# A change to a kernel

A Trainium2 kernel in Tile for eight cores. Each change is traced through the code before it is run; then its result is given, and at the end why.

## The inputs

From the reference program:

~~~python
kernel_name = 'mk_vit_tower_d1_tok_img1024_r4_5c4c7e'
~~~

The reference program's inputs, by name, type and shape, before any split over the cores:

~~~text
x: bfloat16 [64, 3, 224, 224]
L0_tok_W: bfloat16 [768, 256]
L0_attn_Wq_down: bfloat16 [256, 1024]
L0_attn_Wk_down: bfloat16 [256, 1024]
L0_attn_Wv_down: bfloat16 [256, 1024]
L0_attn_Wq_up_c: bfloat16 [64, 8]
L0_attn_Wq_up_e: bfloat16 [64, 8]
L0_attn_Wk_up_c: bfloat16 [64, 8]
L0_attn_Wk_up_e: bfloat16 [64, 8]
L0_attn_Wv_up: bfloat16 [64, 16]
L0_attn_Wc: bfloat16 [256, 256]
L0_ffn_w1: bfloat16 [1024, 256]
L0_ffn_b1: bfloat16 [1024]
L0_ffn_w2: bfloat16 [256, 1024]
L0_ffn_b2: bfloat16 [256]
~~~

## The kernel

This version passes the check below.

~~~python
from contextlib import ExitStack
import numpy as np
import ml_dtypes
import concourse.bass as bass
from concourse import mybir
from concourse.replica_groups import get_cc_xor_peer_info
BF = mybir.dt.bfloat16
FH = mybir.dt.float16
F32 = mybir.dt.float32
ACTF = mybir.ActivationFunctionType
ALU = mybir.AluOpType
AX = mybir.AxisListType
T = 196
NI = 8
PAIR = 2 * T
NG = NI // 2
LAG = 7
NTOK = NI * T
TT = 112
EPS = 1e-5
SHIFT = 36.0
M_MAX = 3.0e4
L_HI = float(np.exp(80.0))
L_LO = float(np.exp(-74.0))
def input_shard_spec():
    return {"x": (("core_a", "core_b", "hbm"), None, None, None)}
def _constants():
    bf = ml_dtypes.bfloat16
    ident = np.eye(128, dtype=np.float32)
    q = np.arange(128)[:, None]
    k = np.arange(128)[None, :]
    mask = np.where(k > q, -1e30, 0.0).astype(np.float32)
    mask4 = np.tile(mask, (1, 4))
    sel = np.zeros((128, 4, 128), np.float32)
    for g in range(4):
        for t in range(4):
            sel[32 * g + t, t, :] = -1.0
    gm = np.zeros((128, 128), np.float32)
    for g in range(4):
        b = 32 * g
        for d in range(8):
            gm[b + d, b + d] = 1.0
            for src in (8, 16):
                for dst in (8, 16):
                    gm[b + src + d, b + dst + d] = 1.0
    ones = np.full((128, 128), 1.0 / 256, np.float32)
    cen = np.zeros((128, 2, 256), np.float32)
    for c in range(2):
        for p in range(128):
            cen[p, c, :] = -1.0 / 256
            cen[p, c, c * 128 + p] += 1.0
    gneg = np.zeros((128, 128), np.float32)
    for g in range(4):
        gneg[32 * g : 32 * g + 32, 32 * g + 24] = -0.5
    bfc = np.concatenate([ident, mask4, ones, cen.reshape(128, -1), gneg], axis=1).astype(bf)
    fhc = np.concatenate([sel.reshape(128, -1), gm, ident], axis=1).astype(np.float16)
    inv = 1.0 / 10000.0 ** (np.arange(0, 8, 2, dtype=np.float32) / 8)
    fr = np.arange(T, dtype=np.float32)[:, None] * inv[None, :]
    emb = np.concatenate([fr, fr], axis=-1).T
    slot = np.concatenate([np.ones((8, T)), np.cos(emb), np.sin(emb), np.zeros((8, T))], axis=0)
    row24 = (np.arange(128) % 32 == 24).astype(np.float32)[:, None]
    tab = np.concatenate([np.tile(np.tile(slot, (4, 1)), (1, 2)), row24], axis=1).astype(np.float32)
    return bfc, fhc, tab
def kernel(tc, ins, outs):
    nc = tc.nc
    out = outs[0]
    x = ins["x"]
    bfc_np, fhc_np, tab_np = _constants()
    fhc_d = nc.inline_tensor(fhc_np, name="fhc")
    bfc_d = nc.inline_tensor(bfc_np, name="bfc")
    tab_d = nc.inline_tensor(tab_np, name="ropetab")
    with (
        tc.tile_pool(name="const", bufs=1) as cp,
        tc.tile_pool(name="wk", bufs=2) as wk,
        tc.tile_pool(name="dram", bufs=1, space=bass.MemoryType.DRAM) as dp,
        tc.tile_pool(name="mm", bufs=4, space=bass.MemoryType.PSUM) as mm,
        tc.tile_pool(name="sps", bufs=2, space=bass.MemoryType.PSUM) as sps,
    ):
        su_cm = tc.tile_pool(name="setup", bufs=1)
        su = su_cm.__enter__()
        nc.scalar.preload_act_table_set("natural_log_exp_and_others")
        xs = []
        def load_x(g, engs):
            t = su.tile([96, 14, 224], BF, name="xs", bufs=2)
            for k in range(6):
                engs[k % len(engs)].dma_start(
                    out=t[16 * k : 16 * k + 16],
                    in_=x[2 * g + k // 3, k % 3].rearrange("(py i) w -> i py w", i=16),
                )
            xs.append(t)
        hsc = [dp.tile([96, 3136], BF, name=f"scr{g}") for g in range(NG)]
        xtok = []
        wd = {}
        def permute_x(g):
            xp = su.tile([96, 3136], BF, name="xp", bufs=2)
            xpv = xp[:].rearrange("p (j py px) -> p j py px", j=16, py=14)
            xsv = xs[g][:].rearrange("p py (px j) -> p j py px", j=16)
            if g == 0:
                nc.vector.tensor_copy(xpv[:, :, 0:9], xsv[:, :, 0:9])
                nc.scalar.copy(xpv[:, :, 9:14], xsv[:, :, 9:14])
            else:
                for j in range(0, 16, 8):
                    nc.vector.tensor_copy(xpv[:, j : j + 8], xsv[:, j : j + 8])
            nc.sync.dma_start(out=hsc[g][:], in_=xp[:])
            if g == 0:
                load_wd("v", nc.sync)
            t = su.tile([98, 4, 768], BF, name="xtok", bufs=2)
            nc.sync.dma_start(
                out=t[:], in_=hsc[g][:].rearrange("p f -> (p f)").rearrange("(a p f) -> p a f", a=4, f=768)
            )
            xtok.append(t)
        ET = mybir.EngineType
        order = ExitStack()
        order.enter_context(tc.manual_schedule(engines={ET.PE, ET.Activation, ET.DVE, ET.Pool, ET.SP}))
        load_x(0, (nc.sync, nc.scalar))
        bfc = cp.tile([128, bfc_np.shape[1]], BF, name="bfc")
        nc.scalar.dma_start(out=bfc[:], in_=bfc_d[:])
        ident = bfc[:, 0:128]
        mask4 = bfc[:, 128:640]
        ones = bfc[:, 640:768]
        cen = bfc[:, 768:1280].rearrange("p (c f) -> p c f", c=2)
        gneg = bfc[:, 1280:1408]
        us = su.tile([128, 48], BF, name="us")
        uo = 0
        uoff = {}
        for n in ("q_up_c", "q_up_e", "k_up_c", "k_up_e", "v_up"):
            w = ins[f"L0_attn_W{n}"]
            d = w.shape[1]
            uoff[n] = uo
            nc.gpsimd.dma_start(out=us[:, uo : uo + d], in_=w[:, :].unsqueeze(0).to_broadcast([2, 64, d]))
            uo += d
        def load_wd(n, eng):
            wd[n] = su.tile([128, 2, 1024], BF, name=f"wd{n}")
            eng.dma_start(out=wd[n][:], in_=ins[f"L0_attn_W{n}_down"].rearrange("(k p) h -> p k h", p=128))
        load_wd("q", nc.scalar)
        permute_x(0)
        load_wd("k", nc.scalar)
        wtok = cp.tile([128, 6, 256], BF, name="wtok")
        nc.scalar.dma_start(out=wtok[:], in_=ins["L0_tok_W"].rearrange("(k p) h -> p k h", p=128))
        fhc = cp.tile([128, fhc_np.shape[1]], FH, name="fhc")
        nc.scalar.dma_start(out=fhc[:], in_=fhc_d[:])
        sel = fhc[:, 0:512].rearrange("p (t k) -> p t k", t=4)
        gmat = fhc[:, 512:640]
        identh = fhc[:, 640:768]
        tabt = cp.tile([128, PAIR + 1], F32, name="tab")
        nc.scalar.dma_start(out=tabt[:], in_=tab_d[:])
        tab = tabt[:, 0:PAIR]
        kone = tabt[:, PAIR : PAIR + 1]
        load_x(1, (nc.sync,))
        wc = cp.tile([128, 2, 256], BF, name="wc")
        w1n = su.tile([128, 8, 256], BF, name="w1n")
        w2n = su.tile([128, 2, 1024], BF, name="w2n")
        b1b = cp.tile([128, 8], BF, name="b1b")
        b1 = cp.tile([128, 8], F32, name="b1")
        b2 = cp.tile([128, 256], BF, name="b2")
        def late_loads():
            load_x(2, (nc.sync,))
            permute_x(1)
            load_x(3, (nc.sync,))
            nc.sync.dma_start(out=wc[:], in_=ins["L0_attn_Wc"].rearrange("(k p) h -> p k h", p=128))
            nc.sync.dma_start(out=w1n[:], in_=ins["L0_ffn_w1"].rearrange("(k p) d -> p k d", p=128))
            nc.sync.dma_start(out=w2n[:], in_=ins["L0_ffn_w2"].rearrange("(k p) h -> p k h", p=128))
            with nc.allow_non_contiguous_dma(reason="small bias"):
                nc.sync.dma_start(out=b1b[:], in_=ins["L0_ffn_b1"].rearrange("(k p) -> p k", p=128))
            nc.sync.dma_start(out=b2[:], in_=ins["L0_ffn_b2"].rearrange("(o d) -> o d", o=1).to_broadcast([128, 256]))
        u = {}
        for n in "qk":
            ut = cp.tile([128, 64], BF, name=f"u{n}")
            nc.gpsimd.memset(ut[:], 0.0)
            c0, e0 = uoff[f"{n}_up_c"], uoff[f"{n}_up_e"]
            for hh in range(2):
                rows = slice(64 * hh, 64 * hh + 64)
                o = 32 * hh
                nc.gpsimd.tensor_copy(ut[rows, o : o + 8], us[rows, c0 : c0 + 8])
                nc.gpsimd.tensor_copy(ut[rows, o + 8 : o + 16], us[rows, e0 : e0 + 8])
                e = us[rows, e0 : e0 + 8].rearrange("p (i two) -> p i two", two=2)
                r = ut[rows, o + 16 : o + 24].rearrange("p (i two) -> p i two", two=2)
                nc.gpsimd.tensor_scalar(r[:, :, 0], e[:, :, 1], -1.0, None, ALU.mult)
                nc.gpsimd.tensor_copy(r[:, :, 1], e[:, :, 0])
            u[n] = ut
        ut = cp.tile([128, 32], BF, name="uv")
        nc.gpsimd.memset(ut[:], 0.0)
        for hh in range(2):
            rows = slice(64 * hh, 64 * hh + 64)
            nc.gpsimd.tensor_copy(ut[rows, 16 * hh : 16 * hh + 16], us[rows, uoff["v_up"] : uoff["v_up"] + 16])
        u["v"] = ut
        eps = cp.tile([128, 1], F32, name="eps")
        nc.gpsimd.memset(eps[:], EPS)
        nshift = cp.tile([128, 1], F32, name="nshift")
        nc.gpsimd.memset(nshift[:], -SHIFT)
        onec = cp.tile([128, 1], F32, name="onec")
        nc.gpsimd.memset(onec[:], 1.0)
        vaug = [cp.tile([128, 2, 16, 17], BF, name=f"vaug{i}") for i in range(NI)]
        for i in range(NI):
            nc.gpsimd.memset(vaug[i][:, :, :, 16], 1.0)
        rcall = cp.tile([128, NG, 2, 2, 16], F32, name="rcall")
        nc.gpsimd.memset(rcall[:], 1.0)
        qas = [cp.tile([128, 4, PAIR], FH, name=f"qa{g}") for g in range(NG)]
        kas = [cp.tile([128, 4, PAIR], FH, name=f"ka{g}") for g in range(NG)]
        hts = [cp.tile([128, 2, PAIR], BF, name=f"ht{g}") for g in range(NG)]
        h1t = cp.tile([128, 2, NTOK], BF, name="h1t")
        z2t = cp.tile([128, 2, NTOK], BF, name="z2t")
        wf = {}
        for n, width in (("q", 64), ("k", 64), ("v", 32)):
            wdt = su.tile([128, 8, 256], BF, name="wdt", bufs=2)
            for i in range(2):
                ps = mm.tile([128, 8, 128], BF, name="mmt", tag="mm")
                for j in range(8):
                    nc.tensor.transpose(ps[:, j, :], wd[n][:, i, j * 128 : (j + 1) * 128], ident)
                (nc.scalar.copy if i else nc.vector.tensor_copy)(wdt[:, :, i * 128 : (i + 1) * 128], ps[:])
            wf[n] = cp.tile([128, 2, 8 * width], FH, name=f"wf{n}")
            for i in range(2):
                ps = mm.tile([128, 512], F32, name="mmt", tag="mm")
                for j in range(8):
                    nc.tensor.matmul(
                        ps[:, j * width : (j + 1) * width],
                        wdt[:, j, i * 128 : (i + 1) * 128],
                        u[n][:],
                        start=True,
                        stop=True,
                    )
                nc.scalar.activation(
                    wf[n][:, i, :], ps[:, 0 : 8 * width], ACTF.Copy, scale=0.25 if n == "q" else 1.0
                )
        w1t = cp.tile([128, 2, 1024], BF, name="w1t")
        w2t = cp.tile([128, 8, 256], BF, name="w2t")
        alpha1 = cp.tile([128, 8], F32, name="alpha1")
        alpha2 = cp.tile([128, 2], F32, name="alpha2")
        def binarize():
            nc.gpsimd.tensor_copy(b1[:], b1b[:])
            nc.vector.tensor_reduce(alpha1[:], w1n[:], AX.X, ALU.add, apply_absolute_value=True)
            nc.vector.tensor_scalar(alpha1[:], alpha1[:], 1.0 / 256, None, ALU.mult)
            yield
            nc.vector.tensor_reduce(alpha2[:], w2n[:], AX.X, ALU.add, apply_absolute_value=True)
            nc.vector.tensor_scalar(alpha2[:], alpha2[:], 1.0 / 1024, None, ALU.mult)
            yield
            s1 = su.tile([128, 8, 256], BF, name="s1")
            s2 = su.tile([128, 2, 1024], BF, name="s2")
            for i in range(2):
                nc.scalar.activation(s1[:, 4 * i : 4 * i + 4], w1n[:, 4 * i : 4 * i + 4], ACTF.Sign)
                yield
                nc.scalar.activation(s2[:, i], w2n[:, i], ACTF.Sign)
                yield
            yield
            for i in range(2):
                nc.vector.tensor_scalar(s2[:, i, :], s2[:, i, :], alpha2[:, i : i + 1], None, ALU.mult)
            for i in range(2):
                yield
                ps = mm.tile([128, 8, 128], BF, name="mmt", tag="mm")
                for j in range(8):
                    nc.tensor.transpose(ps[:, j, :], s1[:, j, i * 128 : (i + 1) * 128], ident)
                nc.vector.tensor_copy(w1t[:, i, :], ps[:].rearrange("p j f -> p (j f)"))
                ps = mm.tile([128, 8, 128], BF, name="mmt", tag="mm")
                for j in range(8):
                    nc.tensor.transpose(ps[:, j, :], s2[:, i, j * 128 : (j + 1) * 128], ident)
                nc.vector.tensor_copy(w2t[:, :, i * 128 : (i + 1) * 128], ps[:])
        def layernorm(src, n, zdst, stage=False):
            hc = []
            sq = wk.tile([128, 2, PAIR], BF, name="sq", bufs=2)
            for m in range(2):
                ps = mm.tile([128, 512], F32, name="mmt", tag="mm")
                for c in range(2):
                    nc.tensor.matmul(
                        ps[:, 0:n], cen[:, c, m * 128 : (m + 1) * 128], src(c), start=(c == 0), stop=(c == 1)
                    )
                if stage:
                    c = wk.tile([128, PAIR], BF, name="hc", bufs=4)
                    nc.vector.tensor_copy(c[:, 0:n], ps[:, 0:n])
                    nc.vector.tensor_tensor(sq[:, m, 0:n], c[:, 0:n], c[:, 0:n], op=ALU.mult)
                    ps = c
                else:
                    nc.scalar.activation(sq[:, m, 0:n], ps[:, 0:n], ACTF.Square)
                hc.append(ps)
            yield
            var = mm.tile([128, 512], F32, name="mmt", tag="mm")
            for m in range(2):
                nc.tensor.matmul(var[:, 0:n], ones, sq[:, m, 0:n], start=(m == 0), stop=(m == 1))
            rstd = wk.tile([128, PAIR], F32, name="rstd", bufs=2)
            nc.scalar.activation(rstd[:, 0:n], var[:, 0:n], ACTF.Ln, bias=eps[:])
            nc.scalar.activation(rstd[:, 0:n], rstd[:, 0:n], ACTF.Exp, scale=-0.5)
            for m in range(2):
                nc.vector.tensor_tensor(zdst[:, m, 0:n], hc[m][:, 0:n], rstd[:, 0:n], op=ALU.mult)
        def front(g):
            qa, ka, ht = qas[g], kas[g], hts[g]
            xt = wk.tile([128, 6, PAIR], BF, name="xt", bufs=1)
            for fp in range(3):
                yield
                ps = mm.tile([128, 2, PAIR], BF, name="mmt", tag="mm")
                for f2 in range(2):
                    f = 2 * fp + f2
                    for a in range(4):
                        nc.tensor.transpose(
                            ps[:, f2, a * 98 : (a + 1) * 98],
                            xtok[g][:, a, f * 128 : (f + 1) * 128],
                            ident[0:98, 0:98],
                        )
                (nc.vector.tensor_copy if fp == 1 else nc.scalar.copy)(xt[:, 2 * fp : 2 * fp + 2, :], ps[:])
            for m in range(2):
                yield
                ps = mm.tile([128, 512], F32, name="mmt", tag="mm")
                for f in range(6):
                    nc.tensor.matmul(
                        ps[:, 0:PAIR], wtok[:, f, m * 128 : (m + 1) * 128], xt[:, f, :], start=(f == 0), stop=(f == 5)
                    )
                nc.scalar.copy(ht[:, m, :], ps[:, 0:PAIR])
            zt = wk.tile([128, 2, PAIR], FH, name="zt", bufs=2)
            yield
            yield from layernorm(lambda c: ht[:, c, :], PAIR, zt)
            kt = wk.tile([128, 4, PAIR], FH, name="kt", bufs=2)
            def kq(t):
                ps = sps.tile([128, 2, 512], F32, name="s", tag="s")
                for i, n in enumerate("kq"):
                    for c in range(2):
                        nc.tensor.matmul(
                            ps[:, i, 0:PAIR], wf[n][:, c, t * 128 : (t + 1) * 128], zt[:, c, :], start=(c == 0), stop=(c == 1)
                        )
                for i, dst in enumerate((kt, qa)):
                    nc.vector.tensor_tensor(dst[:, t, :], ps[:, i, 0:PAIR], tab, op=ALU.mult)
            prs = {}
            def gsum(t):
                ps = mm.tile([128, 512], F32, name="mmt", tag="mm")
                nc.tensor.matmul(ps[:, 0:PAIR], gmat, kt[:, t, :], start=True, stop=True)
                nc.scalar.activation(ka[:, t, :], ps[:, 0:PAIR], ACTF.Identity, bias=kone)
                tmp = wk.tile([128, PAIR], BF, name="tmp", bufs=2)
                prs[t] = wk.tile([128, PAIR], BF, name="pr", bufs=4)
                if t % 2:
                    nc.gpsimd.tensor_tensor(tmp[:], qa[:, t, :], ka[:, t, :], op=ALU.add)
                    nc.gpsimd.tensor_tensor(prs[t][:], tmp[:], qa[:, t, :], op=ALU.mult)
                else:
                    nc.vector.tensor_tensor(tmp[:], qa[:, t, :], ka[:, t, :], op=ALU.add)
                    nc.vector.tensor_tensor(prs[t][:], tmp[:], qa[:, t, :], op=ALU.mult)
            def mrow(t):
                ps = mm.tile([128, 512], F32, name="mmt", tag="mm")
                nc.tensor.matmul(ps[:, 0:PAIR], gneg, prs[t][:], start=True, stop=True)
                nc.vector.scalar_tensor_tensor(
                    qa[:, t, :], ps[:, 0:PAIR], -M_MAX, qa[:, t, :], op0=ALU.max, op1=ALU.add
                )
            def vproj(im):
                va = vaug[2 * g + im]
                o = im * T
                ps = mm.tile([128, 2, 256], F32, name="mmt", tag="mm")
                for kk, (k0, kn) in enumerate(((0, 128), (128, 68))):
                    for c in range(2):
                        nc.tensor.matmul(
                            ps[0:kn, kk, :], zt[:, c, o + k0 : o + k0 + kn], wf["v"][:, c, :], start=(c == 0), stop=(c == 1)
                        )
                    nc.scalar.copy(va[0:kn, kk, :, 0:16], ps[0:kn, kk, :].rearrange("p (h d) -> p h d", h=16))
            yield
            kq(0)
            yield
            kq(1)
            gsum(0)
            yield
            kq(2)
            gsum(1)
            yield
            kq(3)
            mrow(0)
            yield
            gsum(2)
            vproj(0)
            yield
            gsum(3)
            mrow(1)
            yield
            vproj(1)
            mrow(2)
            yield
            mrow(3)
            yield
        def row_max(g, im):
            qa, ka, o = qas[g], kas[g], im * T
            mr = wk.tile([128, 2, 4, 32], FH, name="mr", bufs=1)
            nc.gpsimd.memset(mr[:], 0.0)
            for gp in range(2):
                s = sps.tile([128, 2, 512], F32, name="s", tag="s")
                for a in range(2):
                    nc.tensor.matmul(s[:, a, :], ident, mask4, start=True, stop=False, skip_group_check=True)
                for t in range(4):
                    for a in range(2):
                        r = slice(32 * (2 * gp + a), 32 * (2 * gp + a) + 32)
                        nc.tensor.matmul(
                            s[:, a, t * 128 : (t + 1) * 128], qa[r, t, o : o + 128], ka[r, t, o : o + 128],
                            start=False, stop=True, skip_group_check=True,
                        )
                nc.vector.reduce_max(
                    mr[:, 0, 2 * gp : 2 * gp + 2, 0:4], s[:].rearrange("p a (t k) -> p a t k", t=4), axis=AX.X
                )
                for tp in range(2):
                    s = sps.tile([128, 2, 512], F32, name="s", tag="s")
                    for t2 in range(2):
                        t = 2 * tp + t2
                        for a in range(2):
                            r = slice(32 * (2 * gp + a), 32 * (2 * gp + a) + 32)
                            nc.tensor.matmul(
                                s[0:68, a, t2 * T : (t2 + 1) * T], qa[r, t, o + 128 : o + T], ka[r, t, o : o + T],
                                start=(t2 == 0), stop=False, skip_group_check=True,
                            )
                    for a in range(2):
                        nc.tensor.matmul(
                            s[0:68, a, 0 : 2 * T].rearrange("p (t k) -> p t k", t=2)[:, :, 128:T],
                            ident[0:68, 0:68],
                            mask4[0:68].rearrange("p (t k) -> p t k", t=4)[:, 0:2, 0:68],
                            start=False, stop=True, skip_group_check=True,
                        )
                    nc.vector.reduce_max(
                        mr[0:68, 1, 2 * gp : 2 * gp + 2, 2 * tp : 2 * tp + 2],
                        s[0:68, :, 0 : 2 * T].rearrange("p a (t k) -> p a t k", t=2),
                        axis=AX.X,
                    )
            mt = wk.tile([128, T], FH, name="mt", bufs=1)
            ps = mm.tile([128, 1024], FH, name="mmt", tag="mm")
            nc.tensor.transpose(ps[:, 0:128], mr[:, 0].rearrange("p g t -> p (g t)"), identh)
            nc.tensor.transpose(ps[:, 128:T], mr[0:68, 1].rearrange("p g t -> p (g t)"), identh[0:68, 0:68])
            nc.vector.tensor_copy(mt[:], ps[:, 0:T])
            return mt
        def attend(g, im, yt, exact):
            qa, ka, va, o = qas[g], kas[g], vaug[2 * g + im], im * T
            if exact:
                mt = row_max(g, im)
            bias = {} if exact else {"bias": nshift[:]}
            p0 = wk.tile([128, 2, 2, 2, 2, T], BF, name="p0", bufs=2)
            p1 = wk.tile([128, 2, 2, 4, 68], BF, name="p1", bufs=2)
            def scores(kn, k0, gp, ts, width, pv, n):
                s = sps.tile([128, 2, 512], F32, name="s", tag="s")
                for i, t in enumerate(ts):
                    rs = [slice(32 * (2 * gp + a), 32 * (2 * gp + a) + 32) for a in range(2)]
                    for a in range(2):
                        nc.tensor.matmul(
                            s[0:kn, a, i * width : (i + 1) * width], ka[rs[a], t, o + k0 : o + k0 + kn],
                            qa[rs[a], t, o + k0 : o + T], start=(i == 0), stop=not exact, skip_group_check=True,
                        )
                    for a in range(2 if exact else 0):
                        nc.tensor.matmul(
                            s[0:kn, a, i * width : (i + 1) * width], sel[rs[a], t, 0:kn], mt[rs[a], k0:T],
                            start=False, stop=True, skip_group_check=True,
                        )
                kw = dict(bias)
                if kw:
                    kw["bias"] = nshift[0:kn]
                nc.scalar.activation(
                    pv, s[0:kn, :, 0 : len(ts) * width].rearrange("p a (t k) -> p a t k", t=len(ts)), ACTF.Exp, **kw
                )
                pm = pv.rearrange("p a t k -> p (a t) k")[:, :, 0:kn]
                nc.gpsimd.affine_select(
                    pm, pm, pattern=[[0, 2 * len(ts)], [1, kn]], compare_op=ALU.is_ge, fill=0.0, base=0,
                    channel_multiplier=-1,
                )
            for gp in range(2):
                for tp in range(2):
                    scores(128, 0, gp, (2 * tp, 2 * tp + 1), T, p0[:, gp, tp], 4)
                    yield
                scores(68, 128, gp, (0, 1, 2, 3), 68, p1[0:68, gp], 8)
                yield
            yb = wk.tile([128, 2, 256], BF, name="yb", bufs=2)
            for qt, (q0, qn) in enumerate(((0, 128), (128, 68))):
                if qt:
                    yield
                ps = mm.tile([128, 512], F32, name="mmt", tag="mm")
                yv = ps[:, 0:272].rearrange("p (h d) -> p h d", d=17)
                for h in range(16):
                    if h and h % (8 >> qt) == 0:
                        yield
                    t, gr = h // 4, h % 4
                    pk0 = p0[:, gr // 2, t // 2, gr % 2, t % 2, q0 : q0 + qn]
                    nc.tensor.matmul(yv[0:qn, h, :], pk0, va[:, 0, h, :], start=True, stop=(qt == 0), skip_group_check=True)
                    if qt == 1:
                        nc.tensor.matmul(
                            yv[0:qn, h, :], p1[0:68, gr // 2, gr % 2, t, :], va[0:68, 1, h, :], start=False, stop=True, skip_group_check=True
                        )
                rc = rcall[0:qn, g, im, qt, :]
                nc.vector.reciprocal(rc, yv[0:qn, :, 16])
                nc.vector.tensor_tensor(
                    yb[0:qn, qt, :].rearrange("p (h d) -> p h d", h=16),
                    yv[0:qn, :, 0:16],
                    rc.unsqueeze(2).to_broadcast([qn, 16, 16]),
                    op=ALU.mult,
                )
            yield
            ps = mm.tile([128, 2, 512], BF, name="mmt", tag="mm")
            for c in range(2):
                nc.tensor.transpose(ps[:, c, 0:128], yb[:, 0, c * 128 : (c + 1) * 128], ident)
                nc.tensor.transpose(ps[:, c, 128:T], yb[0:68, 1, c * 128 : (c + 1) * 128], ident[0:68, 0:68])
            nc.scalar.copy(yt[:, :, o : o + T], ps[:, :, 0:T])
        def post(g, yt):
            gs = slice(g * PAIR, (g + 1) * PAIR)
            for m in range(2):
                if m:
                    yield
                ps = mm.tile([128, 512], F32, name="mmt", tag="mm")
                for c in range(2):
                    nc.tensor.matmul(
                        ps[:, 0:PAIR], wc[:, c, m * 128 : (m + 1) * 128], yt[:, c, :], start=(c == 0), stop=(c == 1)
                    )
                nc.vector.tensor_tensor(h1t[:, m, gs], ps[:, 0:PAIR], hts[g][:, m, :], op=ALU.add)
            yield
            yield from layernorm(lambda c: h1t[:, c, gs], PAIR, z2t[:, :, gs], True)
            yield
        def run(gen, n=None):
            for _ in range(1000 if n is None else n):
                if next(gen, run) is run:
                    return False
            return True
        def chain(*gens):
            for gen in gens:
                yield from gen
        def nothing():
            yield
        def steps(gen, n):
            for _ in range(n):
                run(gen, 1)
                yield
        bz = binarize()
        def xload(g):
            permute_x(g)
            yield
        ps = mm.tile([128, 512], F32, name="mmt", tag="mm")
        for _ in range(14):
            nc.tensor.matmul(ps[:], ident, mask4, start=True, stop=True)
        fronts = [front(g) for g in range(NG)]
        yts = [wk.tile([128, 2, PAIR], BF, name="yt", bufs=4) for g in range(NG)]
        first = attend(0, 0, yts[0], False)
        for slot in range(LAG * (NG - 1) + 20):
            if slot == 4:
                late_loads()
            for g in range(2, NG):
                if slot == LAG * (g - 2) + 9:
                    run(xload(g))
            for g in range(NG):
                if slot >= LAG * g:
                    run(fronts[g], 1)
            if slot >= LAG * 2 and slot % 3 == 0:
                run(bz, 1)
            if slot >= LAG * (NG - 1) + 10 and slot % 2:
                run(first, 1)
        for g in range(NG):
            run(fronts[g])
        side = nothing()
        done = tail = None
        for i in range(NI):
            g, im = divmod(i, 2)
            att = attend(g, im, yts[g], False) if i else first
            for k in range(6 if i else 2):
                run(att, 1)
                if k == 1:
                    if done is not None:
                        run(done)
                    if im == 1 and g > 0:
                        side = chain(side, post(g - 1, yts[g - 1]))
                    side = chain(side, steps(bz, 1))
                if tail is not None:
                    run(tail, 1)
                if k > 1:
                    run(side, 2 if k > 3 else 1)
            done, tail = tail, att
        run(tail, 1)
        run(done)
        run(side)
        run(bz)
        su_cm.__exit__(None, None, None)
        fp_cm = tc.tile_pool(name="ffn", bufs=1)
        fp = fp_cm.__enter__()
        pieces = [(0, 4), (4, 8), (8, 11), (11, 14)]
        sends = [(0, 0, 4), (1, 0, 4), (2, 0, 3), (3, 0, 2), (3, 2, 3)]
        mine = [fp.tile([TT, b - a, 256], BF, name=f"mine{i}") for i, (_, a, b) in enumerate(sends)]
        def ffn(pi):
            a0, a1 = pieces[pi]
            na = a1 - a0
            f0, n = a0 * TT, na * TT
            gt = fp.tile([128, 8, 448], BF, name="gt", bufs=2)
            for j in range(8):
                ps = mm.tile([128, 512], F32, name="mmt", tag="mm")
                for c in range(2):
                    nc.tensor.matmul(
                        ps[:, 0:n], w1t[:, c, j * 128 : (j + 1) * 128], z2t[:, c, f0 : f0 + n], start=(c == 0), stop=(c == 1)
                    )
                nc.scalar.activation(
                    gt[:, j, 0:n], ps[:, 0:n], ACTF.Gelu, bias=b1[:, j : j + 1], scale=alpha1[:, j : j + 1]
                )
                yield
            gv = gt[:, :, 0:n].rearrange("p j (s a) -> p j s a", a=na)
            hv = h1t[:, :, f0 : f0 + n].rearrange("p c (s a) -> p c s a", a=na)
            for a in range(na):
                ps = mm.tile([128, 512], F32, name="mmt", tag="mm")
                for c in range(2):
                    nc.tensor.matmul(
                        ps[0:TT, c * 128 : (c + 1) * 128], hv[:, c, :, a], ident,
                        start=(c == 0), stop=False, skip_group_check=True,
                    )
                for j in range(8):
                    nc.tensor.matmul(
                        ps[0:TT, 0:256], gv[:, j, :, a], w2t[:, j, :], start=False, stop=(j == 7), skip_group_check=True
                    )
                si, lo = next((i, lo) for i, (p, lo, hi) in enumerate(sends) if p == pi and lo <= a < hi)
                nc.vector.tensor_tensor(mine[si][:, a - lo, :], ps[0:TT, 0:256], b2[0:TT, :], op=ALU.add)
                yield
        early = ffn(0)
        for _ in range(7):
            run(tail, 1)
            run(early, 1)
        run(tail)
        okt = wk.tile([128, NG * 64], F32, name="okt", bufs=1)
        okl = wk.tile([128, NG * 64], F32, name="okl", bufs=1)
        rcf = rcall[:].rearrange("p g i q h -> p (g i q h)")
        nc.vector.tensor_scalar(okt[:], rcf, 1.0 / L_HI, None, ALU.is_ge)
        nc.vector.tensor_scalar(okl[:], rcf, 1.0 / L_LO, None, ALU.is_le)
        nc.vector.tensor_tensor(okt[:], okt[:], okl[:], op=ALU.mult)
        okm = wk.tile([128, 1], F32, name="okm", bufs=1)
        nc.vector.tensor_reduce(okm[:], okt[:], AX.X, ALU.min)
        okp = mm.tile([128, 512], F32, name="mmt", tag="mm")
        nc.tensor.matmul(okp[0:1, 0:1], onec[:], okm[:], start=True, stop=True)
        oki = wk.tile([1, 1], mybir.dt.int32, name="oki", bufs=1)
        nc.vector.tensor_copy(oki[:], okp[0:1, 0:1])
        run(early)
        order.close()
        every = [fp.tile([TT, 7, b - a, 256], BF, name=f"every{i}") for i, (_, a, b) in enumerate(sends)]
        def clear(e):
            nc.gpsimd.memset(e[:].rearrange("p r a d -> p (r a d)").bitcast(F32), 0.0)
        good = nc.values_load(oki[0:1, 0:1], min_val=0, max_val=128)
        with tc.If(good < 128):
            for g in range(NG):
                for im in range(2):
                    run(attend(g, im, yts[g], True))
                if g + 1 < NG:
                    run(post(g, yts[g]))
            run(ffn(0))
        ov = out.rearrange("b t d -> (b t) d").rearrange("(r s) d -> r s d", r=8)
        with tc.collective(
            replica_groups=[list(range(8))], shared_outs=[e[:] for e in every], sems=len(sends)
        ) as cc:
            second, third, fourth = ffn(1), ffn(2), ffn(3)
            last = post(NG - 1, yts[NG - 1])
            def compute(si):
                if si == 1:
                    for _ in range(3):
                        run(last, 1)
                        run(second, 3)
                    nc.scalar.preload_act_table_set("natural_log_exp_and_others")
                    run(second, 1)
                    run(last)
                    nc.scalar.preload_act_table_set("gelu_and_others")
                    run(second)
                elif si == 2:
                    run(third, 8)
                    for _ in range(3):
                        run(fourth, 2)
                        run(third, 1)
                    run(third)
                elif si == 3:
                    run(fourth, 4)
                elif si == 4:
                    run(fourth)
            for si, (pi, lo, hi) in enumerate(sends):
                a0, na = pieces[pi][0], pieces[pi][1] - pieces[pi][0]
                f0, n = a0 * TT, na * TT
                with tc.manual_schedule(engines={ET.PE, ET.Activation, ET.DVE}):
                    compute(si)
                for arm in tc.SwitchCoreId([mybir.EngineType.Pool], n=128):
                    r = arm.logical % 8
                    if r:
                        if si == 0:
                            clear(every[0])
                        to = get_cc_xor_peer_info(arm.logical, r)
                        cc.remote_dma(
                            every[si][:, r - 1], mine[si][:], remote_sem=cc.sems[si],
                            pid=to.peer_pid, routing_id=to.peer_routing_id, dma_engine_mask=to.peer_dma_mask,
                        )
                        if si + 1 < len(sends):
                            clear(every[si + 1])
                    else:
                        if si == 0:
                            cc.wait_entry_barrier(synchronizes=[e[:] for e in every])
                        total = sum(get_cc_xor_peer_info(arm.logical + k, k).peer_dma_mask.bit_count() for k in range(1, 8))
                        cc.wait_inc(cc.sems[si], total, acquire=[every[si][:]])
                mv = ov[:, f0 : f0 + n].rearrange("r (p a) d -> p r a d", p=TT)[:, :, lo:hi]
                if hi - lo == na:
                    mv = mv.rearrange("p r a d -> p r (a d)")
                    src = lambda t: t.rearrange("p r a d -> p r (a d)")
                else:
                    src = lambda t: t
                nc.sync.dma_start(out=mv[:, 0], in_=src(mine[si][:].unsqueeze(1))[:, 0])
                for r0, r1 in ((1, 4), (4, 8)):
                    for a in range(1 if hi - lo == na else hi - lo):
                        if hi - lo == na:
                            nc.sync.dma_start(out=mv[:, r0:r1], in_=src(every[si][:, r0 - 1 : r1 - 1]))
                        else:
                            nc.sync.dma_start(out=mv[:, r0:r1, a], in_=every[si][:, r0 - 1 : r1 - 1, a])
        fp_cm.__exit__(None, None, None)
~~~

## The check

Each version is built for the chip and then run in the instruction-level simulator with its race detector on. The run must end, and the outputs must be finite and agree with the reference within bounds. A version can fail by a data race, a semaphore race, a deadlock, NaN or inf, wrong values, a read of memory that it has not written, or a refusal by the build. The simulator fills memory that was never written with NaN and refuses most reads of bytes that still belong to an earlier tile. Tile gives a tile its slot at its first write; tiles of one tag take their slots in the order in which the code first writes them, while other ready work may be reordered; a deadlock over slots is found when the kernel is built. The race detector takes semaphore waits and drains, with what follows from them, as order. Queue order serves between TensorE's matmuls and transposes, except in the row-tile case below; on another engine it does not order a compute instruction's write after an earlier compute instruction's read, whatever the distance. It also counts as data races, when nothing orders them, two engines on one PSUM bank and 32-partition quadrant, reads included; two matmuls from different row tiles of one tiling mode into one bank and quadrant; and two Pool instructions in which different Q7 cores both read or both write the same 16 partitions, the cores being counted from each operand's start partition. A wait on an engine's compute instruction covers its earlier compute instructions. Most reads of SBUF or PSUM bytes last written under another tensor's name are refused, padding included.

## Change 1, to the kernel above

~~~diff
--- before.py
+++ after.py
@@ -561,7 +561,7 @@
         fp_cm = tc.tile_pool(name="ffn", bufs=1)
         fp = fp_cm.__enter__()
         pieces = [(0, 4), (4, 8), (8, 11), (11, 14)]
-        sends = [(0, 0, 4), (1, 0, 4), (2, 0, 3), (3, 0, 2), (3, 2, 3)]
+        sends = [(0, 0, 4), (1, 0, 2), (1, 2, 4), (2, 0, 2), (2, 2, 3), (3, 0, 2), (3, 2, 3)]
         mine = [fp.tile([TT, b - a, 256], BF, name=f"mine{i}") for i, (_, a, b) in enumerate(sends)]
         def ffn(pi):
             a0, a1 = pieces[pi]
@@ -637,18 +637,21 @@
                         run(second, 3)
                     nc.scalar.preload_act_table_set("natural_log_exp_and_others")
                     run(second, 1)
+                elif si == 2:
                     run(last)
                     nc.scalar.preload_act_table_set("gelu_and_others")
                     run(second)
-                elif si == 2:
+                elif si == 3:
                     run(third, 8)
-                    for _ in range(3):
+                    for _ in range(2):
                         run(fourth, 2)
                         run(third, 1)
+                elif si == 4:
+                    run(fourth, 2)
                     run(third)
-                elif si == 3:
+                elif si == 5:
                     run(fourth, 4)
-                elif si == 4:
+                elif si == 6:
                     run(fourth)
             for si, (pi, lo, hi) in enumerate(sends):
                 a0, na = pieces[pi][0], pieces[pi][1] - pieces[pi][0]
@@ -673,16 +676,10 @@
                         total = sum(get_cc_xor_peer_info(arm.logical + k, k).peer_dma_mask.bit_count() for k in range(1, 8))
                         cc.wait_inc(cc.sems[si], total, acquire=[every[si][:]])
                 mv = ov[:, f0 : f0 + n].rearrange("r (p a) d -> p r a d", p=TT)[:, :, lo:hi]
-                if hi - lo == na:
-                    mv = mv.rearrange("p r a d -> p r (a d)")
-                    src = lambda t: t.rearrange("p r a d -> p r (a d)")
-                else:
-                    src = lambda t: t
-                nc.sync.dma_start(out=mv[:, 0], in_=src(mine[si][:].unsqueeze(1))[:, 0])
+                mv = mv.rearrange("p r a d -> p r (a d)")
+                nc.sync.dma_start(out=mv[:, 0], in_=mine[si][:].rearrange("p a d -> p (a d)"))
                 for r0, r1 in ((1, 4), (4, 8)):
-                    for a in range(1 if hi - lo == na else hi - lo):
-                        if hi - lo == na:
-                            nc.sync.dma_start(out=mv[:, r0:r1], in_=src(every[si][:, r0 - 1 : r1 - 1]))
-                        else:
-                            nc.sync.dma_start(out=mv[:, r0:r1, a], in_=every[si][:, r0 - 1 : r1 - 1, a])
+                    nc.sync.dma_start(
+                        out=mv[:, r0:r1], in_=every[si][:, r0 - 1 : r1 - 1].rearrange("p r a d -> p r (a d)")
+                    )
         fp_cm.__exit__(None, None, None)
~~~

### Trace

1. Hunks in order.
 - `sends` grows from five to seven entries: (0,0,4), (1,0,2), (1,2,4), (2,0,2), (2,2,3), (3,0,2), (3,2,3). This resizes `mine`, `every`, `shared_outs` and `sems=len(sends)`, and shifts the `si` index.
 - `compute` is re-cut over seven indices. It touches `last`, `second`, `third`, `fourth`, the tags `mm` and `gt`, and the two activation-table preloads.
 - The output stores always merge (a d), and the `src` lambda and the per-`a` loop go.

2. Does every piece still have all its rows covered? Piece widths are 4, 4, 3, 3. The entries cover piece 0 with 0..4, piece 1 with 0..2 and 2..4, piece 2 with 0..2 and 2..3, and piece 3 with 0..2 and 2..3. The lookup `next((i, lo) for i, (p, lo, hi) in enumerate(sends) if p == pi and lo <= a < hi)` finds exactly one entry for each a. For pi=1, a=2 it gives si=2, lo=2, so `mine[2][:, 0, :]`; a=3 gives column 1 of two. For pi=2, a=2 it gives `mine[4][:, 0, :]`. All are in bounds.

3. Space: the `a` widths sum to 4+2+2+2+1+2+1 = 14, and before to 4+4+3+2+1 = 14. `mine` is 14·512 bytes and `every` 7·14·512 bytes per partition, both unchanged. The smallest tile is 512 bytes, a size that the old fifth entry already had.

4. Is each `mine[si]` complete when its send is written? `ffn` yields after each of 8 values of j, then after each a.
 - compute(1): the loop `run(last, 1)`, `run(second, 3)` three times gives `second` nine resumes, j=0..7 and a=0. Then `run(second, 1)` does a=1. `mine[1]` holds a=0,1 and is complete.
 - compute(2): `run(last)`, then `run(second)` does a=2,3, which is all of `mine[2]`.
 - compute(3): `run(third, 8)` does j=0..7. Two rounds give `fourth` j=0..3 and `third` a=0,1, so `mine[3]` is whole.
 - compute(4): `fourth` j=4,5, then `run(third)` does a=2, which is `mine[4]`.
 - compute(5): `run(fourth, 4)` does j=6,7, a=0, a=1, which is `mine[5]`.
 - compute(6): a=2, which is `mine[6]`.
 No remote send reads a column that is not yet traced.

5. Does z2t reach the FFN in time? `second` reads tokens 448 to 896, inside groups 0 to 2 (group 2 ends at 1176). `third` reads 896 to 1232 and so needs group 3, which begins at 1176. `post(3)` yields at m=1, before layernorm, inside layernorm, and after it. Three resumes in compute(1) take it to layernorm's inner yield; `run(last)` in compute(2) writes z2t. `third` starts in compute(3), after that write.

6. Could the re-cut alter slot order or starve a tag? The old order was second×9 with last×3, second a=1, rest of last, second a=2,3, third×8, (fourth 2, third 1)×3, fourth 4, fourth rest. Concatenating the new branches gives the same list: the third round is split as `run(fourth, 2)` and `run(third)`, the latter doing a=2. The first writes of tags `mm`, `gt`, `hc`, `sq` and `rstd` therefore come in the same sequence. By lifetimes, the fourth `gt` needs a slot that `second` leaves; the last reader of that slot is a=3 in compute(2), earlier than compute(3). Across layernorm's yield only `hc` (4 buffers) and `sq` (2) stay live, because `stage=True` copies PSUM out. Nothing closes a cycle of slots.

7. Activation tables: `preload_act_table_set("natural_log_exp_and_others")` stands in compute(1), after all eight Gelus of `second`, and the Ln and Exp come in compute(2). Between them `run(second, 1)` issues only matmuls and a Vector add. The gelu preload follows Exp, and the next Gelu is in compute(3). The Trainium skill's ScalarE page warns that a function missing from the active set yields wrong results without a fault, but adds that this is normally prevented: a load is put before every activation that needs one.

8. Semaphores and arms. `cc.sems[si]` runs to 6 with `sems` equal to 7. Each sending core (r≠0) sends once per si to the core `logical ^ r`, the r=0 core of its group, and that core waits on that si's own semaphore for `total`, a sum of mask bit counts that does not depend on shape. One semaphore per send means that a later transfer cannot fill an earlier wait; the Trainium skill's DMA page asks for exactly that separation. Whether the collective caps `sems` is not visible; 7 is small against 256 per core.

9. Are all bytes of `every` written on senders too, since every core runs the stores? At si=0 the arm clears `every[0]`, sends, and clears `every[1]`. At si=1..5 it clears `every[2]` to `every[6]`. All seven are cleared, each before its stores are traced. On the r=0 core the remote writes fill slots r-1 = 0..6, `acquire=[every[si][:]]` gates the reads, and the entry barrier lists all of `every`. The clear's bitcast sees 7·width·256 bf16 elements, an even count in each case.
 Remote shapes: `every[si][:, r - 1]` is [112, w, 256] and `mine[si][:]` is [112, w, 256].

10. Does the merged store address the right DRAM rows? In `mv`, steps in elements are p: na·256, r: 1568·256, a: 256, d: 1. Slicing lo:hi only moves the offset, and a's step 256 equals d's count, so (a d) is one run of w·256 even when w < na. For (1,2,4), partition p writes tokens 448+4p+2 and +3. With w=1 the run is 256 elements.
 `mv[:, 0]` is [112, w·256], as is `mine[si][:].rearrange("p a d -> p (a d)")`. `mv[:, 1:4]` is [112, 3, w·256] against `every[si][:, 0:3]`; `mv[:, 4:8]` has four against `every[si][:, 3:7]`. On the SBUF side, dim 0 alone steps partitions. The removed loop wrote the same elements one a at a time, and no wait sat in it.

11. Do stores of one piece collide? (1,0,2) and (1,2,4) interleave 1 KiB runs within each partition's 2 KiB; the element sets are disjoint. Similarly, (2,0,2) and (2,2,3) share no element.
 On Pool, each added send has a memset and a wait as neighbours, on different tiles: the send writes the remote `every[si]` while the clear touches the local `every[si + 1]`.

12. Weighing: generator counts, program order, shapes, clears and waits all agree. The riskiest new access is the store of a partial piece through the merged (a d) view; it is closed by the a step of 256 equalling the d count, from `rearrange("r (p a) d -> p r a d", p=TT)`. The remaining doubt is an unseen limit on collective semaphores or sends. The forecast is that the version passes.

Verdict before the run: it passes the check (chance of passing: 88 in 100).

### Result

The version passed the check.

## Why change 1 passed

A near version read memory that it had not written, or went out of bounds:

~~~text
concourse.bass_interp.WorkerFailure: Worker process crashed during simulation: 1 (exit code 1), 2 (exit code 1), 3 (exit code 1), 4 (exit code 1), 5 (exit code 1), 6 (exit code 1), 7 (exit code 1), 8 (exit code 1)
Worker 1 raised RuntimeError: Attempt to read data for sbuf tensor z2t_225 (id: 52) accessed memory that's uninitialized
(The other workers' errors are in this exception's `raised`, and on stderr.)
~~~

From that version to this one:

~~~diff
--- before.py
+++ after.py
@@ -652,5 +652,5 @@
                 elif si == 5:
                     run(fourth, 4)
-                else:
+                elif si == 6:
                     run(fourth)
             for si, (pi, lo, hi) in enumerate(sends):
~~~

The place most easily broken is compute(0). `mine[0]` already comes from `ffn(0)`, run as `early`, so the branch chain must match nothing at `si == 0`. Here it does: the tests run from `if si == 1` to `elif si == 6`.

In the near version the last branch is `else: run(fourth)`. At `si == 0` it runs the whole of `fourth`. Piece 3 is (11, 14), so it reads tokens 1232 to 1568 of `z2t`. These belong to group 3 (1176 to 1568). Only `last = post(NG - 1, yts[NG - 1])` writes that group. The earlier side work posts groups 0 to 2, and the `If` block skips group 3 through `if g + 1 < NG`.

`last` starts in compute(1) and writes `z2t` at `run(last)` in compute(2). The near version's message, uninitialized data in `z2t_225`, fits that read; the exact matmul is likely, as the message names only the tensor.

With `elif si == 6`, `fourth` first runs in compute(3). The rule is that for most reads the bytes must be written before they are read. It comes from the check and the message; the branch order in the code meets it.

The trace in hindsight. Step 5 decided it by placing the `z2t` write of group 3 in compute(2), before `third`; with step 4, `fourth` also starts later, in compute(3). Neither step says what compute(0) does, which is where the near version broke.

Step 5's "and so needs group 3" is right, and "inside groups 0 to 2" is true but wider than `second` needs: tokens 448 to 896 lie in groups 1 (392 to 784) and 2 (784 to 1176). Step 11's "a memset and a wait as neighbours" is false: sends and clears are in the `if r` arm, `cc.wait_inc` is in the other, and by default it executes nothing.

The pass settles the doubt about seven semaphores for the build and simulator; the chip was not run.

To carry over. When a branch chain over a send index is renumbered, check what every index runs, index 0 included. A closing `else` also takes the indices no test names, and here that runs a reader before its writer.
